# A change to a kernel

A Trainium2 kernel in raw Bass. Each change is traced through the code before it is run; then its result is given, and at the end why.

## The inputs

The reference program's inputs, by name, type and shape:

~~~text
L0_attn_x: float32 [1, 2048, 128]
L0_attn_ln1_w: float32 [128]
L0_attn_mu_r: float32 [128]
L0_attn_mu_k: float32 [128]
L0_attn_mu_v: float32 [128]
L0_attn_mu_w: float32 [128]
L0_attn_mu_g: float32 [128]
L0_attn_Wr: float32 [128, 128]
L0_attn_Wk: float32 [128, 128]
L0_attn_Wv: float32 [128, 128]
L0_attn_Wg: float32 [128, 128]
L0_attn_Wo: float32 [128, 128]
L0_attn_w0: float32 [128]
L0_attn_wA: float32 [128, 64]
L0_attn_wB: float32 [64, 128]
L0_attn_u: float32 [16, 8]
L0_attn_gn_w: float32 [16, 8]
L0_attn_gn_b: float32 [16, 8]
L0_attn_ln2_w: float32 [128]
L0_attn_ffn_w1: float32 [128, 512]
L0_attn_ffn_w2: float32 [512, 128]
L0_ffn_w_switch: float32 [128, 8]
L0_ffn_b_switch: float32 [8]
L0_ffn_w1: float32 [8, 128, 512]
L0_ffn_b1: float32 [8, 512]
L0_ffn_w2: float32 [8, 512, 128]
L0_ffn_b2: float32 [8, 128]
L0_c: float32 [1, 128]
L0_wmod: float32 [128, 768]
L1_attn_in_proj_w: float32 [512, 128]
L1_attn_conv_w: float32 [256, 1, 4]
L1_attn_conv_b: float32 [256]
L1_attn_x_proj_w: float32 [296, 256]
L1_attn_dt_proj_w: float32 [256, 8]
L1_attn_dt_proj_b: float32 [256]
L1_attn_A_log: float32 [256, 16]
L1_attn_D_param: float32 [256]
L1_attn_out_proj_w: float32 [128, 256]
L1_ffn_gate_w: float32 [16, 128]
L1_ffn_expert_bias: float32 [16]
L1_ffn_w_gate: float32 [16, 128, 128]
L1_ffn_w_up: float32 [16, 128, 128]
L1_ffn_w_down: float32 [16, 128, 128]
L1_ffn_shared_gate_w: float32 [128, 128]
L1_ffn_shared_up_w: float32 [128, 128]
L1_ffn_shared_down_w: float32 [128, 128]
L1_c: float32 [1, 128]
L1_wmod: float32 [128, 768]
~~~

## The kernel

This version passes the check below. Parts that the changes do not touch are left out, as marked.

~~~python
import itertools
from contextlib import ExitStack
import concourse.bass as bass
from concourse import mybir
P = 128
T = 2048
N = 512
NCH = T // N
WD_AT = 38600
ARENA_W = WD_AT + 3 * 17 * P
NT = T // P
H, DK = 16, 8
# ... lines 13 to 19 left out
NS = 16
DI = 2
KC = 4
DTR = 8
E1, TOPK = 16, 8
NQ = NCH * NS
TURNS = NCH * (E1 + 1)
LAG = 4
LAST = NCH - 1
SIDE_STEPS = {"y_copy": ["y_copy_0", "y_copy_1"], "gated": ["gated_0", "gated_1"], "rsF": ["lnF", "rsF"], "turned": ["g_turned"]}
def chain(engine, names, first=NS):
    return [((i + 1) * first + at, name, i) for i in range(LAST) for at, name in names if (engine, name, i) not in (("pe", "g_router", 1), ("act", "g_act", 1))]
def by_turn(*parts):
    table = {}
    for q, name, i in sorted(itertools.chain(*parts), key=lambda item: item[0]):
        table.setdefault(q, []).append((name, i))
    return table
SIDE_AT = {
    "pe": by_turn(chain("pe", [(5, "m_half"), (6, "m_out"), (7, "centre_x"), (8, "centreF"), (9, "varF"), (13, "g_router")]),
                  [(18, "Du0", 1), (19, "Du1", 1), (34, "Du0", 2), (50, "Du0", LAST), (51, "Du1", LAST)],
                  [(62, "g_router", 1), (45, "g_turn", 0), (NQ + 9, "g_turn", 1), (NQ + 15, "g_turn", 2), (NQ + 28, "g_turn", LAST)],
                  [(NQ + 8, "m_half", LAST), (NQ + 8, "m_out", LAST), (NQ + 11, "centreF", LAST), (NQ + 13, "varF", LAST), (NQ + 17, "g_router", LAST)]),
    "act": by_turn(chain("act", [(2, "y_copy"), (6, "gam"), (7, "sqF"), (9, "rsF"), (11, "modF"), (12, "g_act"), (12, "x_hi")]),
                   [(63, "g_act", 1), (46, "turned", 0), (NQ + 10, "turned", 1), (NQ + 16, "turned", 2), (NQ + 29, "turned", LAST)],
                   [(NQ + 11, "sqF", LAST), (NQ + 14, "rsF", LAST), (NQ + 16, "modF", LAST), (NQ + 18, "g_act", LAST), (NQ + 19, "x_hi", LAST)]),
    "dve": by_turn(chain("dve", [(10, "normF")]), [(NQ + 5, "gated", LAST), (NQ + 9, "x_mamba", LAST), (NQ + 15, "normF", LAST)],
                   [(start + k // pace, f"gating{k}", i) for i, (start, pace) in enumerate(((28, 1), (NQ + 1, 4), (NQ + 6, 1), (NQ + 20, 1))) for k in range(4)]),
    "pool": by_turn(chain("pool", [(1, "gated"), (7, "x_mamba"), (12, "x_lo")]), [(NQ + 20, "x_lo", LAST)]),
}
def side_names(name, i):
    if name.startswith("gating"):
        return G_LAST if name[-1] == "0" and i == LAST else G_STEPS[int(name[-1])]
    if name == "g_act" and i < LAST:
        return ["g_act", "g_one"]
    return SIDE_STEPS.get(name, [name])
TURN_BANK = (2, 3, 1, 1)
GATE_BANK = (1, 0, 1, 3)
TAKEN = -2.7182817e38
LAG_E = 4
H_PARTS = LAG_E + 1
W_SLOTS = 7
H_RING = 3
WD_PARTS, WD_STEP = 9, 6
WD_FIRST = 2
SPLIT_AT = {18 + 4 * k: k for k in range(WD_FIRST, WD_PARTS)}
RAW_AT = {24 + 4 * k: k + 2 for k in range(WD_FIRST, WD_PARTS - 2)}
CARRY_TURNS = 2
GATE_PE = {1: [("gate0", 1)], 2: [("gate1", 1)], 3: [("gate0", 2)], 4: [("gate1a", 2)], 5: [("gate1", 2)],
           6: [("gate0a", 3)], 7: [("gate0", 3)], 8: [("gate1a", 3)], 9: [("gate1", 3)],
           10: [("z0", 2)], 11: [("z1", 2)], 12: [("z0", 3)], 13: [("z1", 3)], 14: [("z0", 1)], 15: [("z1", 1)]}
GATE_ACT = {1: ("gate", 0, 1), 2: ("gate", 1, 1), 3: ("gate", 0, 2), 5: ("gate", 1, 2), 7: ("gate", 0, 3), 9: ("gate", 1, 3),
            10: ("z", 0, 2), 11: ("z", 1, 2), 12: ("z", 0, 3), 13: ("z", 1, 3), 14: ("z", 0, 1), 15: ("z", 1, 1)}
STEP_POOL = {4: ("dtg_0", 1), 6: ("dtg_1", 1), 8: ("du_0", 1), 10: ("du_1", 1), 12: ("z0_full", 2), 14: ("z1_full", 2), 15: ("z0_full", 3), 16: ("z1_full", 3),
             17: ("dtg_0", 2), 20: ("dtg_1", 2), 21: ("du_0", 2), 24: ("du_1", 2), 25: ("z0_full", 1), 28: ("z1_full", 1),
# ... lines 74 to 90 stand in the diff
    return next((p for p in range(q - 1, -1, -1) if b_bank(p) == b_bank(q) and p not in POOL_DBU), None)
ROUTE_SCALE = 2.826
VEC = ["ln1_w", "mu_r", "mu_k", "mu_v", "mu_w", "mu_g", "w0", "u", "gn_w", "gn_b", "ln2_w",
       "c0", "c1", "b_rows", "eps5", "eps6", "two", "one", "x_low", "x_sign", "w_low", "w_sign",
       "dt_b0", "dt_b1", "D0", "D1", "cb0", "cb1"] + [f"cw{c}_{j}" for c in range(DI) for j in range(KC)] + \
    [f"A{c}_{n}" for c in range(DI) for n in range(NS)]
CORE = {"centre": P, "mean": P, "eye": P}
CST = {"head_sum": P, "gn_mean": P, "gn_centre": P, "reduce": 2 * 32, "spread": DK * P}
CSTB = {"iota": E0 * CAP, "tri": P, "ones": P, "rank": NT * E0, "seg": NT * E0, "iota_p": E0, "b_switch": NT * E0,
        "w_switch": E0, "b1": E0 * NF, "b2": E0 * P}
WC = {"diag": DI * P, "in": 2 * DI * P, "xp": DI * (DI * P + 3 * 2 * NS + 3 * DTR), "dtp": DI * P, "out": DI * P, "gate": E1, "g_bias": NT // NCH * E1}
BC3 = 3 * 2 * NS
XPW = DI * P + 3 * 2 * NS + 3 * DTR
DT3 = slice(BC3, BC3 + 3 * DTR)
WA = {"Wr": P, "Wk": P, "Wv": P, "Wg": P, "Wo": P, "wA": LORA, "wB": P, "w1": F, "w2": F}
def columns(widths):
    at, out = 0, {}
    for name, w in widths.items():
        out[name] = (at, w)
        at += w
    return out, at
def each_chunk(*steps):
    return [(s, i) for i in range(NCH) for s in steps]
def layernorm(k):
    return ([(f"centre{k}", i) for i in range(NCH)] + [(f"var{k}", i) for i in range(NCH)],
            [(f"sq{k}", i) for i in range(NCH)] + each_chunk(f"ln{k}", f"rs{k}"),
            each_chunk(f"norm{k}", f"mod{k}"))
def rmsnorm(k):
    return (each_chunk(f"ms{k}"), [(f"sq{k}", i) for i in range(NCH)] + each_chunk(f"ln{k}", f"rs{k}"),
            each_chunk(f"norm{k}"))
ORDER = [0, 2, 4, 6, 1, 3, 5, 7]
NR = NCH * DK
LAG_R = 9
KV_AHEAD = 4
CENTRE_BANK, VAR_BANK, SUM_BANK = (1, 2, 6, 0), (4, 5, 7, 3), (0, 1, 0, 3)
SILU_FROM = 24
FIRST_MIX = {"v": 0, "lora_a": 1, "k": 2}
MIXED = {"v": ("Wv", "mu_v"), "lora_a": ("wA", "mu_w"), "k": ("Wk", "mu_k"), "r": ("Wr", "mu_r"), "g": ("Wg", "mu_g")}
PROJECT_AT = {24: [("g", 0)], 25: [("g", 1)], 26: [("head_ruk", 3)], 28: [("g", 2)], 30: [("g", 3)]}
COPY_AT = {25: [("g_silu", 0)], 26: [("g_silu", 1), ("gn_gates", 0)], 28: [("gn_gates", 1)], 29: [("g_silu", 2)], 30: [("gn_gates", 2)], 31: [("g_silu", 3)]}
RUK_AT, BONUS_AT, V_LO_AT, SUM_AT = {22: 3}, {27: 3}, {}, {2 * DK - 1: 0, 3 * DK - 1: 1, NR - 2: 2}
for _j in range(LAST):
    _q, _late = _j * DK, int(_j == 0)
    PROJECT_AT.update({_q + _late: [("v", _j + 1)], _q + 2 + _late: [("lora_a", _j + 1)], _q + 3 + _late: [("k", _j + 1)], _q + 4 + _late: [("lora_b", _j + 1)],
                       _q + 6: [("r", _j + 1)], _q + 7: [("head_ruk", _j)]})
    COPY_AT.update({_q + 1 + _late: [("v_copy", _j + 1), ("v_hi", _j + 1)], _q + 3 + _late: [("lora_tanh", _j + 1)], _q + 4 + _late: [("k_copy", _j + 1)],
                    _q + 5 + _late: [("w_exp", _j + 1), ("decay", _j + 1)], _q + 7: [("r_copy", _j + 1)]})
    RUK_AT[_q + 2 + 2 * _late], BONUS_AT[_q + 7], V_LO_AT[_q + 1 + _late] = _j, _j, _j + 1
PROJECT_AT[2], COPY_AT[3] = [("r", 0)], [("r_copy", 0)]
PROJECT_BANK = {("v", 0): (6, ("lnA", 2)), ("lora_a", 0): (7, ("lnA", 3)), ("k", 0): (4, ("mod_copy", 0)), ("lora_b", 0): (5, ("mod_copy1", 0)), ("r", 0): (1, ("lnB", 1)),
                ("v", 1): (3, ("lnB", 3)), ("v", 2): (3, ("r_copy", 1)), ("v", 3): (3, ("r_copy", 2)),
# ... lines 142 to 151 left out
def sequences():
# ... lines 153 to 232 left out
        [("h_turned", 2), ("h_turned", 3)], one("slot_row", "scale_row", "buf0"), [("e_relu", 1)])
    add(dve, ln_dve, one(*R_STEPS[:8]), [("h_turned_lo", 0)], one(*R_STEPS[8:]))
    for t in range(NT):
        if t % 4 == 2 and t < NT - 4:
            dve.append(("h_turned_lo", t // 4 + 1))
        dve.append(("onehot", t))
        if t in SCALE_STEPS:
            dve.append((SCALE_STEPS[t], 0))
    add(dve, one("buf1"), [("e_relu", 0)])
    for e in range(E0):
        pe += [("e_down", e)] + ([("e_up", e + 2)] if e + 2 < E0 else []) + [(f"combine{j}", 0) for j in COMBINE_AFTER.get(e, ())]
        act += [("y_hi", e)] + ([("e_relu", e + 2)] if e + 2 < E0 and e + 2 not in RELU_DVE else [])
        dve += [(f"place{(3 * e + j) % E0}", (3 * e + j) // E0) for j in range(2)] + [("y_sum", e), (f"place{(3 * e + 2) % E0}", (3 * e + 2) // E0)] + \
            ([("e_relu", e + 2)] if e + 2 in RELU_DVE else []) + [("y_lo", e)]
    combine = lambda i: [(f"combine{e}", i) for e in range(E0)]
    places = lambda i: [(f"place{e}", i) for e in range(E0)]
    xb, z = (lambda i: [("xb0", i), ("xb1", i)]), (lambda i: [("z0", i), ("z1", i)])
    sums = lambda i: [("moe_sum", i), ("moe_scaled", i)]
    conv = lambda c, i: [(f"conv{c}_{j}", i) for j in range(KC - 1)]
    ln_rs, xb_copy = (lambda i: [("lnE", i), ("rsE", i)]), (lambda i: [("xb0_copy", i), ("xb0_scaled", i), ("xb1_copy", i), ("xb1_scaled", i)])
    u, z_silu, dt = (lambda i: [("u0", i), ("u1", i)]), (lambda i: [("z0_silu", i), ("z1_silu", i)]), (lambda i: [("dt0", i), ("dt1", i)])
    raw, sp = (lambda i: [("bc_hi", i), ("dt_hi", i)]), (lambda i: [("sp_0", i), ("sp_1", i)])
    add(pe, [(f"combine{j}", 0) for j in range(E0 - 2, E0)], combine(1), [("centreE", 0)], combine(2), [("varE", 0), ("centreE", 1)], combine(3), [("varE", 1)], xb(0),
        [("centreE", 2), ("varE", 2)], xb(1), [("centreE", 3), ("varE", 3)], xb(2), xb(3),
        [("bc", 0), ("gate0", 0), ("bc", 1), ("gate1", 0), ("z0", 0), ("bc", 2), ("z1", 0)], dt(0), [("bc", 3)], dt(1), dt(2), dt(3))
    add(act, one("a_exp"), [("sqE", 0)], ln_rs(0), [("sqE", 1), ("modE", 0)], ln_rs(1), xb_copy(0), [("sqE", 2), ("modE", 1)], ln_rs(2), xb_copy(1), [("sqE", 3), ("modE", 2)], ln_rs(3),
        [("modE", 3)], u(0), one("dt_w_hi"), xb_copy(2), raw(0), u(1), xb_copy(3), [("gate0_tanh", 0)], raw(1), u(2), [("gate1_tanh", 0), ("z0_silu", 0)], raw(2),
        [("z1_silu", 0)], u(3), one("bc_mid"), sp(0), sp(1), sp(2), sp(3))
    norm_e = lambda i: [("normE", i)]
    rest = lambda i: [("bc_r1", i), ("dt_parts", i)]
    add(dve, [("kept_x", 0), ("kept_x", 1)], sums(0), places(3), one("xb_zero"), [("kept_x", 2)], sums(1), norm_e(0), [("kept_x", 3)], sums(2), norm_e(1), sums(3), conv(0, 0), norm_e(2), conv(1, 0), norm_e(3),
        conv(0, 1), conv(1, 1), one("dt_w"), conv(0, 2), rest(0), conv(1, 2), conv(0, 3), rest(1), conv(1, 3), one("a_neg", "st_zero"), rest(2), [("dt_hi", LAST), ("dt_parts", LAST)],
        [("dtg_0", 0), ("dtg_1", 0), ("bc_hi", LAST), ("bc_r1", LAST), ("dbu0", 0)])
    for k in range(WD_FIRST):
        add(pool, [("w_hi", k), ("w_lo", k)])
    add(pool, each_chunk("x_moe"), [("bc_lo", 0), ("du_0", 0), ("du_1", 0)])
    def side_add(engine, q):
        for name, j in SIDE_AT[engine].get(q, ()):
            engines[engine].extend((step, j) for step in side_names(name, j))
    def y_names(q):
        j, y = divmod(q - LAG, NS)
        return ([("Du1", 2)] if (j, y) == (2, 0) else []) + [(f"y{y}_{c}", j) for c in range(DI)]
    for q in range(NQ + TURNS + LAG_E):
        i, n = divmod(q, NS)
        m = q - NQ
        mi, e = divmod(m, E1 + 1)
        if q < NQ:
            decs = [(f"dec{n}_0", i), (f"dec{n}_1", i)]
            act += decs
            if q in MID_AT:
                act.append(("bc_mid", MID_AT[q]))
            if n == 1 and 1 < q and i <= LAST:
# ... lines 285 to 291 stand in the diff
                pe += [("Du0", 0), ("Du1", 0)]
        else:
            side_add("pe", q)
            if 0 < m < TURNS:
                pe += ([(f"hg{e}", mi)] if m in LATE[2:] else []) + [(f"hu{e}", mi)]
        if m == 0:
            pe += [("hg0", 0)] + y_names(q) + [("hg2", 0)] + y_names(q + 1) + [("hu0", 0)]
        elif LAG <= q < NQ + LAG - 1:
            pe += y_names(q + (m > 0))
        if m >= LAG_E:
            pe.append((f"hd{(m - LAG_E) % (E1 + 1)}", (m - LAG_E) // (E1 + 1)))
        if LAG <= q and q in GATE_PE:
            pe += GATE_PE[q]
        if q < NQ:
            side_add("pe", q)
        if q in GATE_ACT:
            kind, c, j = GATE_ACT[q]
            act += [(f"gate{c}_tanh", j), (f"gate{c}_two", j)] if kind == "gate" else [(f"z{c}_tanh", j), (f"z{c}_half", j), (f"z{c}_one", j)]
        side_add("act", q)
        if q in SPLIT_AT:
            act.append(("w_hi", SPLIT_AT[q]))
            pool.append(("w_lo", SPLIT_AT[q]))
        if q in EARLY_AT:
            j, early = divmod(EARLY_AT[q], E1 + 1)
            pe.append((f"hg{early}", j))
            act.append((f"hg_copy{early}", j))
        if 0 <= m < TURNS:
            act.append((f"silu{e}", mi))
        if 1 <= m <= TURNS:
            act.append((f"h_hi{(m - 1) % (E1 + 1)}", (m - 1) // (E1 + 1)))
        if q + 1 < NQ and q + 1 not in POOL_DBU:
            dve.append((f"dbu{(q + 1) % NS}", (q + 1) // NS))
        if q < NQ:
            dve += [(f"st{n}_0", i), (f"st{n}_1", i)]
            if q in BY_POOL:
                pool.append((f"dbu{BY_POOL[q] % NS}", BY_POOL[q] // NS))
            pool.append((f"sc{n}", i))
            if q in STEP_POOL:
                pool.append(STEP_POOL[q])
            if q in LO_AT:
                pool.append(("bc_lo", LO_AT[q]))
        side_add("dve", q)
        side_add("pool", q)
        if 0 <= m < TURNS:
            dve += [(f"hh{e}", mi)] + ([(f"hw{e}", mi)] if e < E1 else [])
            pool.append((f"h_lo{e}", mi))
            if mi and e == LAG_E + 1:
                dve.append(("x_out", mi - 1))
    dve.append(("x_out", NCH - 1))
    return {"pe": pe, "act": act, "dve": dve, "pool": pool}
SCALE_AT = NT - 5
# ... lines 343 to 349 left out
def build(nc, X_in, vec_in, core_in, cst_in, wA_in, wmod_in, cstB_in, wB1_in, wB2_in, wC_in, sel_in, wD_in, out):
# ... lines 351 to 363 left out
    wc_at, wc_n = columns(WC)
    ctx = ExitStack()
    with ctx:
# ... lines 367 to 380 left out
        c_rows_kept, b_rows_kept, b_loaded = map(sem, ["c_rows_kept", "b_rows_kept", "b_loaded"])
# ... lines 382 to 386 left out
        def upto(step, i=0):
            engine, n = count[step, i]
            return finished[engine], n
# ... lines 390 to 406 left out
        wC = sb("wC", [P, wc_n])
# ... lines 408 to 411 left out
        ASIDE = sb("aside", [P, 2 * N])
# ... lines 413 to 418 left out
        with nc.sbuf_tensor("arena", [P, WD_AT], f32) as ARENA:
# ... lines 420 to 430 left out
        def area(at, n):
            if at >= WD_AT:
                return over_arena(f"area{at}", at, n, f32)
            return ARENA[:, at:at + n]
# ... lines 435 to 446 left out
        def WC_(name):
            a, w = wc_at[name]
            return wC[:, a:a + w]
        wd_flat = over_arena("wD", WD_AT, 3 * (E1 + 1) * P, f32r)
        SV = T + 1
        S = area(0, DK * SV).rearrange("p (v t) -> p v t", v=DK)
        H1 = wC[:, 0:T + 1]
        M0 = area(2 * 2052, T)
        at = DK * SV
        HLN, M2, K, R, DEC, V, G = (area(at + j * T, T) for j in range(7))
        at += 7 * T
        PR = area(at, 8 * N).rearrange("p (s t) -> p s t", s=8)
        v_parts = over_arena("v_parts", WD_AT, 2 * T, f32r).rearrange("p (s t) -> p s t", s=2)
        KVX = over_arena("kv_aside", WD_AT + 2 * T, 2 * N, f32).rearrange("p (s t) -> p s t", s=2)
        WP = over_arena("folded", WD_AT + 2 * T + 2 * N, 4 * P + LORA, f32)
        wp_at = {name: (k * P, wa_at[w][1]) for k, (name, w) in enumerate((n, MIXED[n][0]) for n in ("v", "k", "r", "g", "lora_a"))}
        TA = over_arena("lora_tanh", WD_AT + 2 * T + 2 * N + 4 * P + LORA, N, f32)
# ... lines 464 to 466 left out
        f_x_parts = over_arena("f_x_parts", WD_AT + 4 * F, 2 * T, f32r).rearrange("p (s t) -> p s t", s=2)
# ... lines 468 to 470 left out
        wA = area(at, wa_n)
        cst = area(at + wa_n, cst_n)
        f_w_parts = [F_W_HI[:], over_arena("f_w_lo", at + wa_at["w1"][0], 2 * F, f32r)]
        spread_r = over_arena("spread_r", at + wa_n + cst_at["spread"][0], DK * P, f32r)
        assert at + wa_n + cst_n <= WD_AT, at + wa_n + cst_n
        wmod = area(4 * 2052, 2 * 6 * P).rearrange("p (l k) -> p l k", l=2)
        cstB = area(0, cb_n)
        assert cb_n <= 2780
        place_at = (4100, WD_AT - E0 * N - 104, DK * SV + 3 * T)
        PTS = [over_arena(f"place{k}", at_k, E0 * N, f32r).rearrange("p (e t) -> p e t", e=E0) for k, at_k in enumerate(place_at)]
        WB = area(8200, 8192)
# ... lines 482 to 485 left out
        HT = over_arena("h_turned", WD_AT, 2 * T, f32r).rearrange("p (s t) -> p s t", s=2)
        OH1 = over_arena("onehot", WD_AT + 2 * T, T, f32r).rearrange("p (s c) -> p s c", s=2)
        YB = over_arena("y", WD_AT, 2 * E0 * P, f32r).rearrange("p (s e m) -> p s e m", s=2, e=E0)
        Y32 = area(33000, 2 * P).rearrange("p (s m) -> p s m", s=2)
        at = DK * SV + 7 * T
        BUF = area(at, E0 * CAP)
        HS = area(at + 1024, 2 * N).rearrange("p (s f t) -> p s f t", s=2, f=NF)
        small = lambda k: area(2780 + k * P, P)
        TOKEN_ROW = [small(k)[0:NT] for k in (7, 8)]
        small3 = lambda k: small(k).rearrange("p (t e) -> p t e", e=E0)
        tiny = lambda k: area(at + 3072 + k * NT, NT)
        ST = area(0, ST_RING * N).rearrange("p (k t) -> p k t", k=ST_RING)
        te_at, xbp_at, wide_at = 8200, 12296, 16400
        assert te_at + 2 * T <= xbp_at and xbp_at + DI * (T + 3) <= wide_at
        TE = area(te_at, T)
        HC = over_arena("layer_in", WD_AT + 2 * T, T, f32)
        tanh_at = [te_at + (2 + c) * N for c in range(DI)] + [WD_AT + E0 * 2 * P + k * N for k in range(4)]
        assert tanh_at[-1] + N <= WD_AT + 2 * T
        ZT = {(c, i): over_arena(f"z_tanh{c}_{i}", tanh_at[2 * (i - 1) + c], N, f32) for i in range(1, NCH) for c in range(DI)}
        XBP = area(xbp_at, DI * (T + 3)).rearrange("p (c t) -> p c t", c=DI)
        at = wide_at
        U, Z, DTG, DU = (area(at + j * DI * T, DI * T).rearrange("p (c t) -> p c t", c=DI) for j in range(4))
        at += 4 * DI * T
        ring = lambda buf, s: buf.rearrange("p (s t) -> p s t", s=s)
        CBR = ring(area(at, C_RING * N), C_RING)
        DBU = ring(area(at + C_RING * N, DBU_RING * N), DBU_RING)
        assert at + (C_RING + DBU_RING) * N <= WD_AT
        WM = 3 * (E1 + 1)
        whi_at = ST_RING * N
        prc_at = whi_at + WM * P
        raw_at = prc_at + PR_RING * N
        assert raw_at + 2 * WD_STEP * P <= wide_at
        PRC = ring(area(prc_at, PR_RING * N), PR_RING)
        WRAW = ring(area(raw_at, 2 * WD_STEP * P), 2)
        R1 = area(place_at[0], T)
        DT_HI, DT_X, DT_WHI, DT_W = (over_arena(name, at_k, n, f32r)[DT3] for name, at_k, n in
                                     (("dt_hi", place_at[0], T), ("dt_x", wide_at + 4 * DI * T + C_RING * N, T), ("dt_w_hi", 2780, DI * P), ("dt_w", WD_AT + 3 * T, DI * P)))
        SPR0 = area(te_at, DI * N).rearrange("p (c t) -> p c t", c=DI)
        def step_size(c, i):
            return SPR0[:, c, :] if i == 0 else ch(DU[:, c, :], i)
        def dt_bank(c, i):
            return bank(0) if (c, i) == (1, LAST) else half(c, i)
        HD, TF = Z[:, 0, :], Z[:, 1, :]
        x_parts = over_arena("x_parts", wide_at, 2 * T, f32r).rearrange("p (s t) -> p s t", s=2)
        w_parts = [w.rearrange("p (k m) -> p k m", k=WM) for w in (over_arena("w_hi", whi_at, WM * P, f32r), wd_flat)]
        first_parts = W_FIRST[:].rearrange("p (s k m) -> p s k m", s=2, m=P)
        first_raw = W_FIRST_RAW[:].rearrange("p (s k m) -> p s k m", s=2, m=P)[:, 1]
        DBU_POOL = area(WD_AT, DI * N).rearrange("p (c t) -> p c t", c=DI)
        def weights(part, k):
            return first_parts[:, part, k, :] if k < WD_FIRST * WD_STEP else w_parts[part][:, k, :]
        def dbu_at(q):
            return DBU_POOL if q in POOL_DBU else DBU[:, dbu_slot(q):dbu_slot(q) + DI, :]
        at = 16400 + 3 * DI * T
        rings_at = wide_at + 4 * DI * T
        tail_at = rings_at + (C_RING + DBU_RING) * N
        assert tail_at + N <= WD_AT
        chunk_of = lambda buf, c, i: buf[:, c, i * N:(i + 1) * N]
        slot_at = lambda buf, c, i: wide_at + (2 if buf is DTG else 3) * DI * T + c * T + i * N
        H_HI = [over_arena(f"h_hi{r}", a, N, f32r) for r, a in enumerate([0, N, 2 * N, 3 * N, slot_at(DU, 1, LAST)])]
        H_LO = [over_arena(f"h_lo{r}", a, N, f32r) for r, a in enumerate([4 * N, 5 * N, 6 * N, 7 * N, slot_at(DTG, 1, LAST)])]
# ... lines 546 to 553 stand in the diff
        raw_part = lambda k: WRAW[:, k % 2, 0:(wd_part(k).stop - wd_part(k).start) * P].rearrange("p (k m) -> p k m", m=P)
        DIAG = lambda c: WC_("diag")[:, c * P:(c + 1) * P]
        GAM = lambda i: ch(DTG[:, 0, :], i)
        WEIGHT = lambda i: TF[:, i * N + 128:i * N + 192]
        LEFT = lambda i: TF[:, i * N + 192:i * N + 256]
        INVERSE = lambda i: TF[:, i * N + 256:i * N + 260]
        SELECT = lambda i: TF[:, i * N + 320:i * N + 384]
        row_at = [raw_at + k * N for k in range(3)] + [rings_at + k * N for k in range(W_SLOTS - 3)]
        ROW = [area(a, N) for a in row_at]
        WT = [area(a, N)[0:E1] for a in (tail_at, prc_at, prc_at + N, prc_at + 2 * N)]
        hd_bank = lambda i: 2 * (i % 2)
        def gate_bank(i, lo, hi):
            return bank(GATE_BANK[i])[:, lo:hi]
        def scores(i, k):
            return gate_bank(i, 64 * k, 64 * (k + 1))
        def ch(buf, i, off=0):
            return buf[:, i * N + off:(i + 1) * N + off]
        def half(h, i, rows=P):
            return ps[0:rows, (4 * h + i) * N:(4 * h + i + 1) * N]
        def bank(b, lo=0, hi=P):
            return ps[lo:hi, b * N:(b + 1) * N]
        modcol = lambda layer, k: mod[:, 6 * layer + k:6 * layer + k + 1]
        SA, CA, GA, SB_, CB, GB = range(6)
        block = ctx.enter_context(nc.Block())
        def bcast(col2, e):
            return col2.unsqueeze(2).to_broadcast([P, col2.shape[1], e])
        def expert_b1(e, f):
            a = cb_at["b1"][0] + e * NF + f
            return cstB[:, a:a + 1]
        @block.sync
        def _(sp):
            sp.dma_start(core[:], core_in).then_inc(core_loaded, 16)
            for i in range(NCH):
                sp.dma_start(ch(X, i), ch(X_in, i)).then_inc(x_loaded[i], 16)
                if i == 0:
                    sp.dma_start(vec[:], vec_in).then_inc(vec_loaded, 16)
            sp.dma_start(wmod, wmod_in).then_inc(wmod_loaded, 16)
            sp.dma_start(cst, cst_in).then_inc(cst_loaded, 16)
            sp.dma_start(wA, wA_in).then_inc(wa_loaded, 16)
            sp.dma_start(sel[:], sel_in).then_inc(wc_loaded, 16)
            sp.wait_ge(*upto("prod7", NCH - 1))
            sp.wait_ge(*upto("o", NCH - 1))
            sp.dma_start(cstB, cstB_in).then_inc(cstb_loaded, 16)
            sp.dma_start(w1B, wB1_in).then_inc(wb_loaded, 16)
            sp.dma_start(w2B, wB2_in).then_inc(wb_loaded, 16)
            for k in range(WD_FIRST):
                sp.dma_start(first_raw[:, wd_part(k), :], wD_in[:, wd_part(k), :]).then_inc(wd_loaded[k], 16)
            sp.wait_ge(*upto("g", LAST))
            sp.dma_start(wC[:], wC_in).then_inc(wc_loaded, 16)
            for k, (row, dst, landed) in enumerate((("slot_row", SLB, slots_loaded), ("scale_row", SCB, scales_loaded))):
                sp.wait_ge(*upto(row))
                sp.dma_start(token_rows[k].rearrange("c (t p) -> (c t) p", p=P), TOKEN_ROW[k]).then_inc(token_kept, 16)
                sp.wait_ge(token_kept, 16 * (k + 1))
                for i in range(NCH):
                    sp.dma_start(ch(dst, i), token_rows[k][i:i + 1, :].partition_broadcast(P)).then_inc(landed[i], 16)
            def keep_c_rows(i):
                sp.wait_ge(*upto("bc_r1", i))
                sp.dma_start(c_rows[i * NS:(i + 1) * NS, :], ch(R1, i)[NS:2 * NS]).then_inc(c_rows_kept, 16)
                sp.dma_start(b_rows[i * NS:(i + 1) * NS, :], ch(R1, i)[3 * NS:4 * NS]).then_inc(b_rows_kept, 16)
            def b_row(q):
                j = list(POOL_DBU).index(q)
                sp.wait_ge(b_rows_kept, 16 * (q // NS + 1))
                if j:
                    sp.wait_ge(*turn("dbu{}", list(POOL_DBU)[j - 1]))
                sp.dma_start(B_ROW[:], b_rows[q:q + 1, :].partition_broadcast(P)).then_inc(b_loaded, 16)
            def c_row(q):
                i = q // NS
                if q % NS == 0:
                    sp.wait_ge(c_rows_kept, 16 * (i + 1))
                if q >= C_RING:
                    sp.wait_ge(*turn("sc{}", q - C_RING))
                sp.dma_start(CBR[:, q % C_RING, :], c_rows[q:q + 1, :].partition_broadcast(P)).then_inc(c_loaded[q % C_RING], 16)
            def raw_weights(k):
                if k >= WD_FIRST + 2:
                    sp.wait_ge(*upto("w_lo", k - 2))
                sp.dma_start(raw_part(k), wD_in[:, wd_part(k), :]).then_inc(wd_loaded[k], 16)
            keep_c_rows(0)
            for q in range(C_RING):
                c_row(q)
            b_row(next(iter(POOL_DBU)))
            for i in range(1, NCH):
                keep_c_rows(i)
            sp.wait_ge(*upto(f"conv1_{KC - 2}", NCH - 1))
            for k in range(WD_FIRST, WD_FIRST + 2):
                raw_weights(k)
            for q in range(C_RING, NQ):
                c_row(q)
                if q - C_RING in B_ROW_AT:
                    b_row(B_ROW_AT[q - C_RING])
                if q in RAW_AT:
                    raw_weights(RAW_AT[q])
            def store(i):
                sp.wait_ge(*upto("x_out", i))
                sp.dma_start(out[:, i * N:(i + 1) * N], X[:, i * N:(i + 1) * N]).then_inc(out_stored, 16)
            def weight_row(i, e):
                r = i * E1 + e
                if e == 0:
                    sp.wait_ge(*upto("g_turned", i))
                    sp.dma_start(rows[i * E1:(i + 1) * E1, :], WT[i]).then_inc(rows_kept, 16)
                    sp.wait_ge(rows_kept, 16 * (i + 1))
                if r == 0:
                    sp.wait_ge(*upto("w_lo", WD_PARTS - 1))
                elif r == 3:
                    sp.wait_ge(*upto(f"sc{NS - 1}", NCH - 1))
                if r >= W_SLOTS:
                    sp.wait_ge(*upto(f"hw{(r - W_SLOTS) % E1}", (r - W_SLOTS) // E1))
                sp.dma_start(ROW[r % W_SLOTS], rows[i * E1 + e:i * E1 + e + 1, :].partition_broadcast(P)).then_inc(row_loaded[r % W_SLOTS], 16)
            for i in range(NCH):
                for e in range(E1):
                    if i and e == E1 - 4:
                        store(i - 1)
                    weight_row(i, e)
            store(NCH - 1)
            sp.wait_ge(out_stored, 16 * NCH)
        @block.tensor
        def _(pe):
# ... lines 670 to 878 left out
            def in_proj(step, col0, i, bank_read):
                a = wc_at["in"][0] + col0
                for c in range(DI):
                    pe.wait_ge(*upto(bank_read[c], i))
                    mm(half(1 - c, i), wC[:, a + c * P:a + (c + 1) * P], ch(HC, i), start=True, stop=True).then_inc(*done(f"{step}{c}", i))
# ... lines 884 to 911 left out
            def z(c):
                a = wc_at["in"][0] + (DI + c) * P
                pe.wait_ge(*upto(f"gate{c}_tanh", 0))
                mm(half(c, 0), wC[:, a:a + P], ch(HC, 0), start=True, stop=True).then_inc(*done(f"z{c}", 0))
# ... lines 916 to 937 left out
            def gates(q):
                for step, i in GATE_PE.get(q, ()):
                    if step[0] == "z":
# ... lines 941 to 944 left out
                        a = wc_at["in"][0] + DI * P
                        mm(bank(2 + c), wC[:, a + c * P:a + (c + 1) * P], ch(HC, i), start=True, stop=True).then_inc(*done(step, i))
# ... lines 947 to 974 left out
            def out_product(c, i, step):
                a = wc_at["out"][0] + c * P
                pe.wait_ge(*upto(f"gated_{c}", i))
                mm(bank(2 * (i % 2)), wC[:, a:a + P], ch(U[:, c, :], i), start=(c == 0), stop=(c == DI - 1)).then_inc(*done(step, i))
# ... lines 979 to 990 left out
            def var_f(i):
                pe.wait_ge(*upto("sqF", i))
                mm(bank(2 * (i % 2)), CORE_("mean"), ch(TF, i), start=True, stop=True).then_inc(*done("varF", i))
            def g_router(i):
# ... lines 995 to 997 left out
                for t in range(NT // NCH):
                    last = mm(scores(i, 1)[:, t * E1:(t + 1) * E1], HD[:, (4 * i + t) * P:(4 * i + t + 1) * P], WC_("gate"), start=True, stop=True)
# ... lines 1000 to 1004 left out
                elif i == 1:
                    pe.wait_ge(*upto("gated_1", LAST))
                elif i == 2:
                    pe.wait_ge(*upto("g_w", 1))
                else:
                    pe.wait_ge(*upto("g_turned", i - 1))
                for t in range(NT // NCH):
                    last = nc.tensor.transpose(bank(TURN_BANK[i], 0, E1)[:, t * P:(t + 1) * P], WEIGHT(i)[:, t * E1:(t + 1) * E1], CORE_("eye"))
                last.then_inc(*done("g_turn", i))
            side = {"Du0": lambda i: d_u(0, i), "Du1": lambda i: d_u(1, i), "m_half": m_half, "m_out": m_out, "centre_x": centre_x, "centreF": centre_f, "varF": var_f, "g_router": g_router, "g_turn": g_turn}
            def side_work(q):
                for name, j in SIDE_AT["pe"].get(q, ()):
                    side[name](j)
            def product(out, k, x, wait_lo, start=True, stop=True):
                for wp, xp, last in ((0, 0, False), (1, 0, False), (0, 1, True)):
                    if last and wait_lo:
                        pe.wait_ge(*upto(*wait_lo))
                    r = mm(out, weights(wp, k), x[xp], start=start and (wp, xp) == (0, 0), stop=stop and last)
                return r
            def down(m):
                i, e = divmod(m, E1 + 1)
                if e == 0:
                    pe.wait_ge(*(upto("x_out", i - 2) if i >= 2 else upto("lnF", LAST) if i else upto("g_w", 1)))
                pe.wait_ge(*upto(f"h_hi{e}", i))
                product(bank(hd_bank(i)), 3 * e + 2, [H_HI[m % H_PARTS], H_LO[m % H_PARTS]], (f"h_lo{e}", i),
                        start=(e == 0), stop=(e == E1)).then_inc(*done(f"hd{e}", i))
            def gate_product(m):
                i, e = divmod(m, E1 + 1)
                pe.wait_ge(*upto("x_lo", i))
                if m in EARLY:
                    k, b = EARLY.index(m), 5
                    pe.wait_ge(*upto("w_lo", part_of(3 * e)))
                    pe.wait_ge(*(expert("hg_copy{}", EARLY[k - 1]) if k else turn("dbu{}", ONE_BANK - 1)))
                else:
                    k = LATE.index(m)
                    b = 5 - k % 2
                    if k == 0:
                        pe.wait_ge(*upto("w_lo", WD_PARTS - 1))
                        pe.wait_ge(*expert("hg_copy{}", EARLY[-1]))
                    elif k == 1:
                        pe.wait_ge(*turn("dbu{}", NQ - 1))
                    else:
                        pe.wait_ge(*expert("silu{}", LATE[k - 2]))
                product(bank(b), 3 * e, [ch(x_parts[:, p, :], i) for p in range(2)], None).then_inc(*done(f"hg{e}", i))
            def up_product(m):
                i, e = divmod(m, E1 + 1)
                pe.wait_ge(*(weighted(m - 2) if m >= 2 else upto(f"st{NS - 1}_{m}", NCH - 1)))
                product(bank(6 + m % 2), 3 * e + 1, [ch(x_parts[:, p, :], i) for p in range(2)], None).then_inc(*done(f"hu{e}", i))
            def spread_b(q):
                i, n = divmod(q, NS)
                if q >= 2:
# ... lines 1056 to 1069 stand in the diff
                if q == 0:
                    d_u(0, 0)
                    d_u(1, 0)
                side_work(q)
                if q in EARLY_AT:
                    gate_product(EARLY_AT[q])
            side_work(NQ)
            gate_product(0)
            y_sum(NQ - LAG)
            gate_product(2)
            y_sum(NQ - LAG + 1)
            up_product(0)
            for m in range(1, TURNS + LAG_E):
                side_work(NQ + m)
                if m in LATE[2:]:
                    gate_product(m)
                if m < TURNS:
                    up_product(m)
                if m < LAG - 1:
                    y_sum(NQ + m + 1 - LAG)
                if m >= LAG_E:
                    down(m - LAG_E)
        @block.scalar
        def _(act):
            A = nc.scalar.activation
            def square_of(step, src, dst, waits, i):
                for w in waits:
                    act.wait_ge(*upto(w, i))
                A(ch(dst, i), src, ACT.Square).then_inc(*done(step, i))
            def square(step, src, dst, waits):
                for i in range(NCH):
                    square_of(step, src(i), dst, waits, i)
            def rsqrt_of(k, h, buf, eps, waits, i):
                for w in waits:
                    act.wait_ge(*upto(w, i))
                A(ch(buf, i), half(h, i), ACT.Ln, bias=eps).then_inc(*done(f"ln{k}", i))
                act.wait_ge(*upto(f"ln{k}", i))
                A(ch(buf, i), ch(buf, i), ACT.Exp, scale=-0.5).then_inc(*done(f"rs{k}", i))
            def rsqrt(k, h, buf, eps, waits):
                for i in range(NCH):
                    rsqrt_of(k, h, buf, eps, waits, i)
            def evict(step, h, dst, func, waits, rows=P, scale=1.0):
                for i in range(NCH):
                    for w in waits:
                        act.wait_ge(*upto(w, i))
                    A(ch(dst, i)[0:rows], half(h, i, rows), func, scale=scale).then_inc(*done(step, i))
            nc.scalar.preload_act_table_set("natural_log_exp_and_others")
            act.wait_ge(vec_loaded, 16)
            A(mtmp[:, 0:2], vec[:, VEC.index("c0"):VEC.index("c1") + 1], ACT.Exp, scale=-1.0).then_inc(*done("c_exp"))
            square("sqA", lambda i: half(0, i), T1, ["centreA"])
            rsqrt("A", 1, T1, col("eps5"), ["varA"])
# ... lines 1121 to 1312 left out
            def gate_tanh(c, i):
                act.wait_ge(*upto(f"gate{c}", i))
                A(ch(DTG[:, c, :], i), half(c, 0) if i == 0 else bank(2 + c), ACT.Tanh, scale=0.5).then_inc(*done(f"gate{c}_tanh", i))
                if i:
                    act.wait_ge(*upto(f"gate{c}_tanh", i))
                    A(ch(DTG[:, c, :], i), ch(DTG[:, c, :], i), ACT.Identity, bias=col("two")).then_inc(*done(f"gate{c}_two", i))
# ... lines 1319 to 1348 left out
            def sq_f(i):
                act.wait_ge(*upto("centreF", i))
                A(ch(TF, i), bank(2 * (i % 2) + 1), ACT.Square).then_inc(*done("sqF", i))
            def rs_f(i):
# ... lines 1353 to 1355 left out
                A(ch(TF, i), bank(2 * (i % 2)), ACT.Ln, bias=col("eps5")).then_inc(*done("lnF", i))
                act.wait_ge(*upto("lnF", i))
                A(ch(TF, i), ch(TF, i), ACT.Exp, scale=-0.5).then_inc(*done("rsF", i))
# ... lines 1359 to 1367 left out
            def mod_f(i):
                act.wait_ge(*upto("normF", i))
                A(ch(HD, i), ch(HD, i), ACT.Identity, scale=modcol(1, CB), bias=modcol(1, SB_)).then_inc(*done("modF", i))
# ... lines 1371 to 1378 left out
            def x_hi(i):
                act.wait_ge(*upto("modF", i))
                A(ch(x_parts[:, 0, :], i), ch(HD, i), ACT.Copy).then_inc(*done("x_hi", i))
            act.wait_ge(*upto("a_neg"))
            def decays(q):
# ... lines 1384 to 1387 left out
                for c in range(DI):
# ... lines 1389 to 1392 left out
                    A(bank(6 + c), ch(DTG[:, c, :], i), ACT.Exp,
# ... lines 1394 to 1403 left out
            def split(k):
                act.wait_ge(wd_loaded[k], 16)
                if k == WD_FIRST:
                    act.wait_ge(*upto("bc_lo", LAST))
# ... lines 1408 to 1422 left out
            def gate_copy(m):
# ... lines 1424 to 1426 left out
                if k in GAM_SLOT:
                    act.wait_ge(*upto("x_mamba", GAM_SLOT[k]))
                A(GATED[k], bank(5), ACT.Copy).then_inc(*done(f"hg_copy{e}", i))
            for q in range(NQ):
                decays(q)
                side_work(q)
                if q in EARLY_AT:
                    gate_copy(EARLY_AT[q])
# ... lines 1435 to 1443 left out
            for q in range(TURNS):
                i, e = divmod(q, E1 + 1)
                side_work(NQ + q)
                if q in EARLY:
                    gate = GATED[EARLY.index(q)]
# ... lines 1449 to 1460 left out
        def _(dve):
# ... lines 1462 to 1760 left out
            for c in range(DI):
                dve.wait_ge(*upto(f"sp_{c}", 0))
                stt(ch(DTG[:, c, :], 0), ch(DTG[:, c, :], 0), 2.0, step_size(c, 0), ALU.add, ALU.mult).then_inc(*done(f"dtg_{c}", 0))
            ts(ch(BC, LAST), half(1, LAST, BC3), col("b_rows")[0:BC3], None, ALU.mult).then_inc(*done("bc_hi", LAST))
            bc_r1(LAST)
            def dbu(q):
# ... lines 1767 to 1770 left out
                r = DVE_TURNS.index(q)
                if r >= DBU_RING // DI:
                    dve.wait_ge(*turn("st{}_1", DVE_TURNS[r - DBU_RING // DI]))
                tt(dbu_at(q), bank(b_bank(q)).unsqueeze(1).to_broadcast([P, DI, N]), DU[:, :, i * N:(i + 1) * N],
# ... lines 1775 to 1778 left out
            def norm_f(i):
                dve.wait_ge(*upto("rsF", i))
                tt(ch(HD, i), bank(2 * (i % 2) + 1), ch(TF, i), ALU.mult).then_inc(*done("normF", i))
# ... lines 1782 to 1802 left out
            best8 = lambda i: TF[:, i * N + 264:i * N + 296].rearrange("p (t k) -> p t k", k=8)
# ... lines 1804 to 1835 left out
            for q in range(NQ):
                if q + 1 in DVE_TURNS:
# ... lines 1838 to 1844 left out
            for q in range(TURNS):
# ... lines 1846 to 1852 left out
                gate = GATED[EARLY.index(q)] if q in EARLY else SG[LATE.index(q) % 2]
# ... lines 1854 to 1863 left out
        def _(pool):
# ... lines 1865 to 1935 left out
            def bc_lo(i):
                pool.wait_ge(*upto("bc_mid", i))
                nc.gpsimd.tensor_tensor(ch(BC, i)[0:32], ch(R1, i)[0:32], ch(BC, i)[0:32], ALU.subtract).then_inc(*done("bc_lo", i))
            def dtg(c, i):
                pool.wait_ge(*upto(f"gate{c}_two", i))
                mul(ch(DTG[:, c, :], i), ch(DTG[:, c, :], i), step_size(c, i)).then_inc(*done(f"dtg_{c}", i))
            def du(c, i):
# ... lines 1943 to 1945 left out
                mul(ch(DU[:, c, :], i), ch(U[:, c, :], i), step_size(c, i)).then_inc(*done(f"du_{c}", i))
# ... lines 1947 to 1949 left out
            bc_lo(0)
# ... lines 1951 to 1967 left out
            def dbu(q):
                i, n = divmod(q, NS)
                j = list(POOL_DBU).index(q)
                pool.wait_ge(b_loaded, 16 * (j + 1))
                pool.wait_ge(*upto("du_1", i))
                if j:
                    pool.wait_ge(*turn("st{}_1", list(POOL_DBU)[j - 1]))
                mul(DBU_POOL, B_ROW[:].unsqueeze(1).to_broadcast([P, DI, N]), DU[:, :, i * N:(i + 1) * N]).then_inc(*done(f"dbu{n}", i))
            def x_lo(i):
                pool.wait_ge(*upto("x_hi", i))
                nc.gpsimd.tensor_tensor(ch(x_parts[:, 1, :], i), ch(HD, i), ch(x_parts[:, 0, :], i).bitcast(f32), ALU.subtract).then_inc(*done("x_lo", i))
# ... lines 1979 to 1986 left out
            for q in range(NQ):
# ... lines 1988 to 1998 left out
                if q in LO_AT:
                    bc_lo(LO_AT[q])
# ... lines 2001 to 2012 left out
def kernel(**inputs):
# ... lines 2014 to 2043 left out
    wC = np.concatenate([wc[n] for n in WC], 1)
# ... lines 2045 to 2075 left out
    c = {"iota": row(1 + np.arange(E0 * CAP)), "tri": np.triu(np.ones((P, P))) - 1, "ones": np.ones((P, P)),
         "rank": row(np.tile(E0 - experts, NT)), "seg": row(np.tile(np.arange(NT) > 0, E0)),
         "iota_p": slots, "b_switch": row(np.tile(F0["b_switch"], NT)), "w_switch": F0["w_switch"],
         "b1": F0["b1"].reshape(E0, NF, P).transpose(2, 0, 1).reshape(P, -1), "b2": row(F0["b2"].reshape(-1))}
# ... lines 2080 to 2085 left out
    arrays = {"x": x, "vec": vec, "core": core, "cst": cst, "wA": wA, "wmod": wmod, "cstB": cstB, "wB1": w1B, "wB2": w2B, "wC": wC,
# ... lines 2087 to 2095 left out
~~~

## The check

Each version is built for the chip and then run in the instruction-level simulator with its race detector on. The run must end, and the outputs must be finite and agree with the reference within bounds. A version can fail by a data race, a semaphore race, a deadlock, NaN or inf, wrong values, a read of memory that it has not written, or a refusal by the build. The simulator fills memory that was never written with NaN and refuses most reads of bytes that still belong to an earlier tile.

## Change 1, to the kernel above

~~~diff
--- before.py
+++ after.py
@@ -74,17 +74,19 @@
              29: ("dtg_0", 3), 32: ("dtg_1", 3), 36: ("du_0", 3), 40: ("du_1", 3)}
 MID_AT, LO_AT = {0: 1, 1: 2, 2: 3}, {3: 1, 5: 2, 7: 3}
 C_RING, DBU_RING, PR_RING, ST_RING = 4, 6, 2 * LAG, 8
-EARLY_AT = {32: 1, 33: 3, 35: 5, 36: 7, 42: 9, 43: 11, 47: 13, 48: 18, 49: 20, 51: 15, 52: 22, 58: 24, 59: 26, 60: 28, 62: 30, 63: 32}
+EARLY_AT = {32: 1, 33: 3, 35: 5, 36: 7, 42: 9, 43: 11, 44: 6, 46: 8, 47: 13, 48: 18, 49: 20, 50: 10, 51: 15, 52: 22, 53: 12, 54: 24, 55: 26, 56: 28, 57: 14, 58: 30, 59: 32, 60: 19, 61: 23}
 EARLY = list(EARLY_AT.values())
 LATE = [m for m in range(TURNS) if m not in EARLY]
-GAM_SLOT = {3: 0, 10: 1, 15: 2}
+GAM_SLOT = {3: 0, 11: 1, 22: 2}
 ONE_BANK = 30
-POOL_DBU = {7: 4, 13: 10, 19: 14, 27: 23, 37: 33, 52: 48, 57: 54, 61: 58}
+POOL_DBU = {5: 2, 47: 43, 52: 48, 56: 53, 59: 56, 62: 59}
 BY_POOL = {ahead: q for q, ahead in POOL_DBU.items()}
-B_ROW_AT = {4: 13, 10: 19, 14: 27, 23: 37, 33: 52, 48: 57, 54: 61}
+B_ROW_AT = {2: 47, 43: 52, 48: 56, 53: 59, 56: 62}
 DVE_TURNS = [q for q in range(NQ) if q not in POOL_DBU]
 def dbu_slot(q):
     return DI * ((DVE_TURNS.index(q) - len(DVE_TURNS) + 1) % (DBU_RING // DI))
+def rows_at(q):
+    return [p for p in DVE_TURNS if p > 1 and q == (p - 1 if p <= ONE_BANK else p)]
 def b_bank(q):
     return 4 + q % 2 if q < ONE_BANK else 4
 def b_before(q):
@@ -285,7 +287,7 @@
                 act.append((f"carry{NS // CARRY_TURNS - 1}", i - 1))
             elif n % CARRY_TURNS == 1 and n > 1 and i < LAST:
                 act.append((f"carry{n // CARRY_TURNS - 1}", i))
-            pe += [("b0", 0), ("b1", 0)] if q == 0 else [(f"b{n}", i)] if q > 1 and q not in POOL_DBU else []
+            pe += [("b0", 0), ("b1", 0)] if q == 0 else [(f"b{p % NS}", p // NS) for p in rows_at(q)]
             if q < LAG:
                 pe += GATE_PE.get(q, [])
             if q == 0:
@@ -546,8 +548,12 @@
         SG = [DBU[:, k, :] for k in (2, 3)]
         HW = [DBU[:, 4, :], DBU[:, 5, :], chunk_of(DU, 0, LAST)]
         assert len(H_HI) == len(H_LO) == H_PARTS and len(HW) == H_RING
-        GATED = [chunk_of(DU, 0, 0), chunk_of(DU, 1, 0), chunk_of(DTG, 1, 0), chunk_of(DTG, 0, 0), chunk_of(DU, 0, 1), chunk_of(DU, 1, 1), chunk_of(DTG, 1, 1),
-                 ASIDE[:, 0:N], ASIDE[:, N:2 * N], HD[:, 0:N], chunk_of(DTG, 0, 1), TF[:, 0:N], chunk_of(DU, 0, 2), chunk_of(DU, 1, 2), chunk_of(DTG, 1, 2), chunk_of(DTG, 0, 2)]
+        first_free = [area(whi_at + k * N, N) for k in range(3)] + [area(WD_AT + DI * N, N)]
+        dead_at = wc_at["out"][0] - 3 * N
+        dead = [wC[:, dead_at + k * N:dead_at + (k + 1) * N] for k in (1, 2, 0)]
+        GATED = [chunk_of(DU, 0, 0), chunk_of(DU, 1, 0), chunk_of(DTG, 1, 0), chunk_of(DTG, 0, 0), ASIDE[:, 0:N], ASIDE[:, N:2 * N]] + first_free + \
+                [chunk_of(DU, 0, 1), chunk_of(DTG, 0, 1), chunk_of(DU, 1, 1), chunk_of(DTG, 1, 1), HD[:, 0:N], TF[:, 0:N]] + dead + \
+                [chunk_of(DU, 0, 2), chunk_of(DU, 1, 2), chunk_of(DTG, 1, 2), chunk_of(DTG, 0, 2)]
         assert len(GATED) == len(EARLY)
         wd_part = lambda k: slice(k * WD_STEP, min((k + 1) * WD_STEP, WM))
         part_of = lambda k: k // WD_STEP
@@ -1056,14 +1062,13 @@
                     pe.wait_ge(*turn("dbu{}", b_before(q)))
                 mm(bank(b_bank(q)), sel[:, n, :], BC[:, i * N:(i + 1) * N], start=True, stop=True).then_inc(*done(f"b{n}", i))
             pe.wait_ge(*upto("sp_1", 1))
+            pe.wait_ge(*upto("bc_lo"))
             for q in range(NQ):
                 i, n = divmod(q, NS)
-                if n == 0:
-                    pe.wait_ge(*upto("bc_lo", i))
-                if q != 1 and q not in POOL_DBU:
-                    spread_b(q)
-                if q == 0:
-                    spread_b(1)
+                if q % NS == NS - 1 and i < LAST:
+                    pe.wait_ge(*upto("bc_lo", i + 1))
+                for p in range(2) if q == 0 else rows_at(q):
+                    spread_b(p)
                 if q >= LAG:
                     y_sum(q - LAG)
                 gates(q)
~~~

### Trace

1. The diff, in order.
- `EARLY_AT` grows from 16 to 23 entries. This changes `EARLY` and `LATE`, which set the bank 5 products, the `hg_copy` steps and `SG` parity.
- `GAM_SLOT` becomes {3:0, 11:1, 22:2}.
- `POOL_DBU` and `B_ROW_AT` change. These touch `B_ROW`, `DBU_POOL`, `b_loaded`, `b_rows_kept` and, through `DVE_TURNS`, every `dbu_slot`.
- `rows_at` is new, and `sequences` uses it for the PE order of the `b` rows.
- `GATED` is rebuilt over `first_free`, `dead`, ASIDE, HD, TF, DU and DTG.
- The PE loop moves the `bc_lo` waits and issues b rows through `rows_at`.

2. Do the lengths agree? `EARLY` = 1,3,5,7,9,11,6,8,13,18,20,10,15,22,12,24,26,28,14,30,32,19,23, which is 23. `GATED` is 6 + 4 + 6 + 3 + 4 = 23. The assert holds. `LATE` starts 0,2,4,16,17,21, so the hard-wired `gate_product(0)` and `gate_product(2)` are still LATE[0] and LATE[1].

3. Is each b row issued exactly once, in the counted order? At q=0 the code issues 0 and 1. At q=1, `rows_at` gives [2]. At q=4 it gives [] because 5 belongs to Pool. At q=15 it gives [16], at q=29 [30], at q=30 [], at q=31 [31], and at q=63 [63]. `sequences` calls the same function before y, gates and side work. The build loop has that same order, so the PE counts match.

4. Can the earlier row overwrite a bank still being read? `spread_b(p)` waits on `turn("dbu{}", b_before(q))` with its own argument. b2 at turn 1 waits dbu0 (bank 4). b7 waits dbu3, as 5 is skipped. b30 (bank 4) waits dbu28, and b31 waits dbu30. For a cycle, dbu(p-2) would have to need PE work after turn p-1. It sits in DVE turn p-3, needing its own row, already issued, and older states. No cycle appears.

5. Is BC complete for an early row? b16 at q=15 reads chunk 1. `if q % NS == NS - 1 and i < LAST` waits bc_lo(1) just before it. q=31 and q=47 wait chunks 2 and 3 ahead of rows 32 and 48. Chunk 0 is waited before the loop. The Pool issues bc_lo 1, 2 and 3 at turns 3, 5 and 7, so none waits on PE turn 15.

6. Pool turns: BY_POOL = {2:5, 43:47, 48:52, 53:56, 56:59, 59:62}. dbu59 in Pool turn 56 waits st56_1. That needs dbu56 (Pool turn 53) and dec56, and neither depends on sc56. dbu62 in turn 59 waits st59_1, which needs dbu59 from turn 56. Both close.

7. B_ROW: b_row(5) is preloaded. b_row(47) goes out after c_row(6) and waits dbu5, placed in Pool turn 2 ahead of sc2. Rows 52, 56, 59 and 62 each wait on the previous Pool dbu, from turns 43, 48, 53 and 56. The one buffer has a single DMA in flight, and `b_loaded` is waited at 16*(j+1). For `b_rows_kept`, row 47 asks 48 of 64. Several DMAs share this semaphore, and the Trainium skill's DMA page warns that a later DMA's engine completions can fill such a count. The first jump is now later, after `conv1` and six c rows, and the ring's c_row(16) makes the same kind of partial claim on another semaphore. A small risk stays; the kept rows of chunk 2 are old by then.

8. Slot shift: `DVE_TURNS` grows from 56 to 58. dbu0 now has slot 2*((0-57)%3) = 0, where it was 2*((0-55)%3) = 4. `DT_X` lies over DBU slots 0 to 3 on the DT3 partitions, and PE reads it in dt(0) to dt(3). Could dbu0 overwrite it first? dbu0 reads `bank(b_bank(0))`, the product of b0, and b0 follows dt(3) in the PE list. The TensorE page of the Trainium skill states that MATMULs start and complete in program order. So b0's completion implies dt(3) is done. The wait itself is in unprinted lines of `dbu`, but the operand needs it. dbu1 on slots 2 and 3 is covered likewise. At the end, 60 takes slot 2, 61 slot 4 and 63 slot 0. SG (2, 3) again follows 60.

9. `first_free`: whi_at = 4096, so the slots cover 4096 to 5632. w_hi parts start at index 12, column 5632; the first twelve come from `first_parts`. ST ends at 4096. The fourth slot is WD_AT+1024 to +1536, between DBU_POOL's end and w_lo's start at +1536. No later writer is visible. R1 (4100 to 6148) lies under the first three. Its Pool readers end at `bc_lo(LAST)`, which split(2) waits on ACT at turn 26; the copies come at turns 44, 46 and 47. The DMA readers of R1 were issued on SP before `raw_weights(2)`, whose `wd_loaded[2]` the split waits on. Part 2's own write from 5632 already overlaps chunks 2 and 3 of R1.

10. `dead`: WC offsets are diag 0, in 256, xp 768, dtp 1520, out 1776, gate 2032, g_bias 2048. dead_at = 240. The slots are 752–1264 (turn 55), 1264–1776 (turn 56) and 240–752 (turn 57). `out`, read by m_out(LAST) at NQ+8, begins at 1776 and is untouched. Gate weights (in xp) and z weights (512–768) are last read by PE turn 15.

11. Columns 240–256 belong to `diag` for c=1. Is it used after turn 57? Du1(LAST) is at turn 51. The copy waits on hg14, issued at PE turn 57 after it, so the read is complete. The body of `d_u` and of `y_sum` is left out; whether `y_sum` uses DIAG cannot be read here, though the D skip is the step that fits it.

12. Reused chunks. DU and DTG chunk 1 are written from turn 49, and their readers end at turn 31, apart from GAM(1). Index 11 is DTG(0,1) and GAM_SLOT waits x_mamba(1), in Pool turn 39. Index 22 is DTG(0,2) at turn 61 and waits x_mamba(2), turn 55. DU chunk 2 is first written at 58; Pool's dbu47 read ended before st47. HD chunk 0 at turn 53: x_lo(0) is waited by `gate_product`, and g_router(0) precedes it on PE. TF chunk 0 at 54: g_turn(0) was at PE turn 45. ASIDE moves from turns 48–49 to 42–43; its other users are unprinted. Anything periodic per chunk would already have collided with the copies standing from 48 to the end.

13. Inputs and weights of early products. Largest i is 1, and x_lo(1) comes at turn 44, before 18 at turn 48. Part k is split at 18+4k. m=6 needs part 3 (turn 30), 11 at 43 needs part 5 (38), 13 at 47 needs part 6 (42), and 15 at 51 needs part 7 (46). Bank 5's first product waits dbu29, still a DVE turn. Later ones wait the previous `hg_copy`. LATE[0] waits hg_copy of 23, and hg16 waits silu of 2. All are backward.

14. Weighing: no printed line gives a failure. The riskiest new access is the ACT write into wC 240–256 at turn 57, closed by PE order after Du1(LAST). Next is dbu0 over DT_X, closed by b0 following dt(3). Residual doubt lies in unprinted users of ASIDE and DIAG. The forecast is that the version passes.

Verdict before the run: it passes the check (chance of passing: 80 in 100).

### Result

The version failed with a semaphore race.

~~~text
SemaphoreRace: SP (I-114) waits for semaphore $124 b_rows_kept >= 48, which can be met by SP (I-97) (incremented it to 32), SP (I-100) (incremented it to 48) and also by SP (I-100) (incremented it to 48), SP (I-103) (incremented it to 64): on hardware the wait may pass after either.
~~~

## Trying a fix

Step 7 found this fault and dismissed it: I-114 is the wait for `b_row(47)` on `b_rows_kept` >= 48, and I-103's unordered increment to 64 can replace I-97's. Waiting for all `16 * NCH` cures it; the partial `c_rows_kept` wait gets the same mend.

~~~diff
--- before.py
+++ after.py
@@ -619,5 +619,5 @@
             def b_row(q):
                 j = list(POOL_DBU).index(q)
-                sp.wait_ge(b_rows_kept, 16 * (q // NS + 1))
+                sp.wait_ge(b_rows_kept, 16 * (NCH if j else 1))
                 if j:
                     sp.wait_ge(*turn("dbu{}", list(POOL_DBU)[j - 1]))
@@ -626,5 +626,5 @@
                 i = q // NS
                 if q % NS == 0:
-                    sp.wait_ge(c_rows_kept, 16 * (i + 1))
+                    sp.wait_ge(c_rows_kept, 16 * (NCH if i else 1))
                 if q >= C_RING:
                     sp.wait_ge(*turn("sc{}", q - C_RING))
~~~

Only `keep_c_rows(0)` has been issued when the first waits ask 16; every later wait comes after all four calls and asks 64, so no increment stays uncounted. No deadlock arises, since SP has already passed the `bc_r1` waits. What remains is a fault that the message hid: left-out users of `ASIDE` or of the `diag` columns, or readers of R1 under `first_free`. The printed order speaks for a pass. Chance of passing: 77 in 100.

The patched version passed the check.

The run confirms that the message is gone, and the check found no second fault behind it; the patched version was not run on a chip. The patch cures the fault, as 64 leaves no copy to stand in for another. The `c_rows_kept` hunk was not tested alone, and no message shows that it was needed. The price is a wider wait: `c_row(16)` now also waits for the copies of chunks 2 and 3, and `b_row(47)` for chunk 3's.

## Why change 1 failed

The message names a count that different increments can meet. An increment that the wait does not count is safe where it is ordered after the wait or after the increments that the wait counts; I-103's is ordered after neither, and no wait that SP has passed shows it landed. In the kernel before the change the first `b_rows_kept` target above 16 came after `c_row(14)`; likely an order that existed by then protected it, though the printed lines do not show one.

A chip could be harmed. The Trainium skill's DMA page says that completion is not FIFO per issuing engine. Row 47 could be read from DRAM before it lands.

The trace in hindsight. Step 7 reached the place and closed it wrongly. It noted "row 47 asks 48 of 64" and the page's warning, then wrote "A small risk stays; the kept rows of chunk 2 are old by then". Age is not an order. It also leaned on `c_row(16)` making "the same kind of partial claim", which is no protection.

The printed code was enough to doubt the wait. `for i in range(1, NCH):` with `keep_c_rows(i)` issues three copies with no wait on `b_rows_kept` between them. `b_row(47)` follows `c_row(6)`, and the waits that SP has passed from `keep_c_rows(0)` on are on `bc_r1`, `conv1`, early `sc` steps, and `c_rows_kept` and `b_rows_kept` at 16. None of them waits for these copies. The old keys gave the targets 16, 16, 32; the new ones go from 16 straight to 48.

Step 7 also said "The first jump is now later, after `conv1` and six c rows", which is false. The first target above 16 used to be row 19's, after `c_row(14)`. It is now row 47's, after `c_row(6)`, the seventh c row, so it comes earlier.

Step 14 then dropped this doubt and named only `wC`, `DT_X` and the unprinted users of ASIDE and DIAG. Its "no printed line gives a failure" is false: the lines of `keep_c_rows` and `b_row` with the new tables give this one.

To carry over. When a table change moves a wait on a semaphore shared by several DMAs, list which DMAs are already issued there. If the target is below their full total, look for an order, such as one that puts every uncounted increment after the wait or after the counted ones. Without it, and without a wait already passed that shows these DMAs landed, the count does not name the DMA needed, however long ago that DMA was issued.
